# A change to a kernel

A Trainium2 kernel in Tile. Each change is traced through the code before it is run; then its result is given, and at the end why.

## The inputs

From the reference program:

~~~python
kernel_name = 'mk_conv_preact_d4_conv_nhwc128_8b66a7'
~~~

The reference program's inputs, by name, type and shape:

~~~text
x: float32 [4, 128, 128, 128]
L0_conv_w_off: float32 [72, 128]
L0_conv_b_off: float32 [72]
L0_conv_w_def: float32 [128, 128, 3, 3]
L1_conv_W: float32 [9, 128, 128]
L2_conv_Wself: float32 [128, 128]
L2_conv_Wm: float32 [128, 128]
L2_conv_Wk: float32 [128, 128]
L3_conv_norm_g: float32 [128]
L3_conv_norm_b: float32 [128]
L3_conv_left_w: float32 [128, 128]
L3_conv_left_b: float32 [128]
L3_conv_right_w: float32 [128, 128]
L3_conv_right_b: float32 [128]
L3_conv_lgate_w: float32 [128, 128]
L3_conv_lgate_b: float32 [128]
L3_conv_rgate_w: float32 [128, 128]
L3_conv_rgate_b: float32 [128]
L3_conv_ogate_w: float32 [128, 128]
L3_conv_ogate_b: float32 [128]
L3_conv_onorm_g: float32 [128]
L3_conv_onorm_b: float32 [128]
L3_conv_to_out_w: float32 [128, 128]
L3_conv_to_out_b: float32 [128]
~~~

## The kernel

This version passes the check below. Parts that the changes do not touch are left out, as marked.

~~~python
from contextlib import ExitStack
from functools import partial
from itertools import chain
import concourse.bass as bass
import concourse.tile as tile
from concourse import mybir
from concourse.masks import make_identity
from concourse._compat import with_exitstack
F32 = mybir.dt.float32
I32 = mybir.dt.int32
BF16 = mybir.dt.bfloat16
AF = mybir.ActivationFunctionType
ALU = mybir.AluOpType
AX = mybir.AxisListType
PSUM = bass.MemoryType.PSUM
DRAM = bass.MemoryType.DRAM
P = 128
B = 4
S = 128
NG = 4
NK = 9
NL = NK * NG
CG = P // NG
GS = 4
NGN = P // GS
PADW = S + 2
GN_EPS = 1e-5
LN_EPS = 1e-5
TAPS = 9
NQ = 4
DQ = P // NQ
RY, RX = 3, 4
# ... lines 33 to 44 stand in the diff
    c = Consts()
    c.ident = pool.tile([P, P], F32, name="ident")
    make_identity(nc, c.ident)
    c.ones = pool.tile([P, P], F32, name="ones")
    nc.vector.memset(c.ones, 1.0)
# ... lines 50 to 56 left out
    nc.gpsimd.affine_select(
        out=gview, in_=gview, pattern=[[-GS, NGN], [0, GS]], compare_op=ALU.is_ge,
        fill=0.0, base=0, channel_multiplier=1,
    )
    nc.gpsimd.affine_select(
        out=gview, in_=gview, pattern=[[GS, NGN], [0, GS]], compare_op=ALU.is_ge,
        fill=0.0, base=GS - 1, channel_multiplier=-1,
# ... lines 64 to 67 left out
def scale_shift(nc, c, pool, mean, var, tag):
    std = pool.tile([P, 1], F32, name=f"std_{tag}")
    nc.scalar.activation(std, var, AF.Sqrt, bias=c.eps)
# ... lines 71 to 73 left out
    nc.vector.tensor_scalar(t, mean, s, -1.0, ALU.mult, ALU.mult)
    return std, s, t
def gn_free(nc, c, work, keep, psum, stats, tag):
# ... lines 77 to 85 left out
    nc.vector.tensor_tensor(d, mcol, mean_bc, ALU.subtract)
    nc.vector.tensor_tensor(d, d, d, ALU.mult)
    nc.vector.tensor_tensor(d, d, mv[:, :, 1], ALU.add)
    wide = work.tile([P, 2, NGN, GS], F32, name="gf_wide")
    nc.vector.tensor_copy(wide[:, 0], mcol.unsqueeze(2).to_broadcast([P, NGN, GS]))
    nc.vector.tensor_copy(wide[:, 1], d.unsqueeze(2).to_broadcast([P, NGN, GS]))
# ... lines 92 to 100 left out
def gn_part(nc, c, work, keep, psum, stats, tag):
# ... lines 102 to 108 left out
    nc.vector.tensor_tensor(d, mv[:, 0:1], mean, ALU.subtract)
    nc.vector.tensor_tensor(d, d, d, ALU.mult)
# ... lines 111 to 116 left out
def gn_steps(nc, c, work, keep, psum, stats, tag, got):
# ... lines 118 to 130 left out
    nc.vector.tensor_tensor(d, mcol, mean_bc, ALU.subtract)
    nc.vector.tensor_tensor(d, d, d, ALU.mult)
    nc.vector.tensor_tensor(d, d, mv[:, :, 1], ALU.add)
    wide = work.tile([P, 2, NGN, GS], F32, name="gf_wide")
    nc.vector.tensor_copy(wide[:, 0], mcol.unsqueeze(2).to_broadcast([P, NGN, GS]))
    nc.vector.tensor_copy(wide[:, 1], d.unsqueeze(2).to_broadcast([P, NGN, GS]))
# ... lines 137 to 144 left out
    mvp = work.tile([P, 2], F32, name="gf_mvp")
    nc.vector.tensor_copy(mvp, col)
    yield
    got.extend(scale_shift(nc, c, keep, mvp[:, 0:1], mvp[:, 1:2], tag))
    yield
# ... lines 150 to 156 stand in the diff
        ps_g = ctx.enter_context(tc.tile_pool(name="l0ps_g", bufs=1, space=PSUM))
        ps_t = ctx.enter_context(tc.tile_pool(name="l0ps_t", bufs=2, space=PSUM))
        ps_v = ctx.enter_context(tc.tile_pool(name="l0ps_v", bufs=2, space=PSUM))
        ps_c = ctx.enter_context(tc.tile_pool(name="l0ps_c", bufs=1, space=PSUM))
        woff = wp.tile([P, 2 * NL], F32, name="woff")
# ... lines 162 to 176 stand in the diff
            nc.vector.memset(mask, 1.0)
            nc.gpsimd.affine_select(
                out=mask, in_=mask, pattern=[[1, LANES]], compare_op=ALU.is_ge,
                fill=0.0, base=0, channel_multiplier=-NS,
            )
            nc.gpsimd.affine_select(
# ... lines 183 to 240 stand in the diff
                nc.scalar.dma_start(
                    t[0:NXB, 0:2].rearrange("x r s c -> x (r s c)"), zrow
                )
# ... lines 244 to 263 stand in the diff
        three = ctx.enter_context(tc.tile_pool(name="l0three", bufs=3))
# ... lines 265 to 271 stand in the diff
            for r in range(S // RC):
                for h in range(2):
                    xc = one.tile([P, RC, S // 2], F32, name="xhalf")
                    nc.sync.dma_start(
                        xc, x[b, :, r * RC : (r + 1) * RC, h * S // 2 : (h + 1) * S // 2]
                    )
                    for _ in range(4):
# ... lines 279 to 285 left out
        def count_at_once(b, stats):
            for r in range(S // RC):
                xc = three.tile([P, RC, S], F32, name="xc", tag="v")
                nc.sync.dma_start(xc, x[b, :, r * RC : (r + 1) * RC, :])
                for g in range(NGN):
                    nc.vector.bn_stats(stats[:, g, r, :], xc[:, :, g * GS : (g + 1) * GS])
        def scales_of(b, stats):
            got = []
            yield from gn_steps(nc, c, one, keep, ps_g, stats, "x", got)
            _, s, t = got
            across = ps_g.tile([2 * NL, 2, P], F32, name="st_ps", tag="gn_ps")
            for i, v in enumerate((s, t)):
                diag = one.tile([P, P], F32, name=f"diag_{i}")
                nc.vector.tensor_scalar(diag, c.ident, v, None, ALU.mult)
# ... lines 300 to 302 left out
            yield
            st = keep.tile([2 * NL, 2, P], F32, name="st")
            nc.vector.tensor_copy(st, across)
            koff = keep.tile([2 * NL, S], F32, name="koff")
            nc.vector.tensor_scalar(koff, st[:, 1], wsum, boff, ALU.mult, ALU.add)
# ... lines 308 to 348 stand in the diff
                yield
                off = one.tile([2 * NL, RO, S], F32, name="off")
                nc.vector.tensor_tensor(
                    off, po, st[:, 0].unsqueeze(1).to_broadcast([2 * NL, RO, S]), ALU.mult
                )
                nc.gpsimd.tensor_tensor(
# ... lines 355 to 369 stand in the diff
                            ranges[:, i, n : n + 1], flat, AX.X, (ALU.max, ALU.min)[i]
                        )
# ... lines 372 to 408 stand in the diff
            for g in range(NG):
                nc.sync.dma_start(
                    t[g * NS : (g + 1) * NS, :, g * CG : (g + 1) * CG],
                    tabs[b][0:NXB, RY * SX * j : RY * SX * j + NS, g * CG : (g + 1) * CG].rearrange(
                        "x l c -> l x c"
# ... lines 414 to 446 stand in the diff
                    start=True, stop=True,
                )
            return vp
# ... lines 450 to 464 stand in the diff
        def finish(b, y0, y1, pc, xr, stats):
            y = y0
            while y < y1:
                r = y % RC
                if r == 0:
                    chunk[b] = two.tile([P, RC, S], F32, name="x1c")
                n = min(RC - r, y1 - y)
                nc.vector.scalar_tensor_tensor(
                    chunk[b][:, r : r + n, :], pc[:, y - y0 : y - y0 + n, :], 0.0,
# ... lines 474 to 476 left out
                if y % RC == 0:
                    to_count.extend(
                        (stats[:, g, y // RC - 1, :], chunk[b][:, :, g * GS : (g + 1) * GS])
                        for g in range(NGN)
                    )
                    nc.sync.dma_start(x1[b, :, y - RC : y, :], chunk[b])
        def count(n):
            for _ in range(min(n, len(to_count))):
                nc.vector.bn_stats(*to_count.pop(0))
        def convolved(b, y0, y1, terms, stats, first, each):
            n = y1 - y0
            xr = one.tile([P, RY, S], F32, name="xres")
            nc.sync.dma_start(xr[:, 0:n], x[b, :, y0:y1, :])
            pc = ps_c.tile([P, RY, S], F32, name="conv_ps")
            todo = [(term, kx) for term in terms for kx in range(3)]
            for m, ((ky, at, v, k0, r0, r1), kx) in enumerate(todo):
# ... lines 493 to 499 stand in the diff
            yield
            finish(b, y0, y1, pc, xr, stats)
        def terms_of(j, before, now):
            if j == 0:
                return 0, 1, [(2, 0, now, 6, 2, 3), (1, 0, now, 3, 1, 2), (0, 0, now, 0, 0, 1)]
            return RY * j - 2, RY * j + 1, [
# ... lines 506 to 508 left out
        blocks = [(b, j) for b in range(B) for j in range(NYB)]
        norms = [None] * B
        ready = [0] * B
        beside = {"now": None, "norms": [], "rows": 0, "count": iter(())}
# ... lines 513 to 516 left out
        def counting(b):
            stats = one.tile([P, NGN, S // RC, 6], F32, name="stats0")
            yield from count_of(b, stats)
            beside["norms"].append(scales_of(b, stats))
        def step():
            if beside["now"] is None:
                b, y0 = divmod(beside["rows"], S)
                if beside["norms"]:
# ... lines 525 to 531 stand in the diff
                next(beside["now"])
            except StopIteration:
                beside["now"] = None
# ... lines 535 to 542 stand in the diff
        rows_in, spreads, tentss, ms = {}, {}, {}, {}
        made = [0, 0, 0]
# ... lines 545 to 561 stand in the diff
        def load_row(n):
# ... lines 563 to 569 stand in the diff
        for n in range(3):
            load_group(n)
        count_at_once(0, stats)
        for _ in scales_of(0, stats):
            pass
        load_row(0)
        load_row(1)
        pixel_tiles = {0: load_pixels(*blocks[0])}
        for k in range(NK + 2):
            advance(0, k + 1)
            advance(1, k)
            advance(2, k - 1)
        vps, before, convs, stats = None, None, iter(()), None
        for n, (b, j) in enumerate(blocks):
            load_row(n + 2)
            if n + 1 < len(blocks):
                pixel_tiles[n + 1] = load_pixels(*blocks[n + 1])
            pix = pixel_tiles.pop(n)
            m = ms.pop(n).rearrange("p k r c -> p (k r) c")
            end = j + 1 == NYB
            if end:
                me = one.tile([LANES, 3, PADW], F32, name="me")
                ends = [None] * 3
            v = three.tile([P, NK, RY, PADW], F32, name="v")
            vk = v.rearrange("p k r c -> p (k r) c")
            for i in range(NG_X):
                unit = n * NG_X + i
                if vps is not None:
                    keep_samples(*vps)
                advance(0, target(unit + 2))
                next(convs, None)
                vps = sample(m, pix, i, NK * RY), vk, i, NK * RY
                advance(1, target(unit + 1))
                advance(2, target(unit))
# ... lines 604 to 614 stand in the diff
                    next(beside["count"], None)
                elif b + 1 < B:
                    beside["count"] = counting(b + 1)
            for _ in convs:
                pass
            if j == 0:
                if b:
                    count(len(to_count))
                    beside["norms"].append(x1_norm(b - 1, stats))
                stats = one.tile([P, NGN, S // RC, 6], F32, name="stats1")
            if not end:
                convs = convolved(b, *terms_of(j, before, v), stats, 6 if j else 9, 2)
            else:
                keep_samples(*vps)
                vps = None
                ve = one.tile([P, 3, 1, PADW], F32, name="ve")
                vek = ve.rearrange("p k r c -> p (k r) c")
                for i in range(NG_X):
                    keep_samples(sample(me, pix, i, 3), vek, i, 3)
# ... lines 634 to 641 left out
        for _ in convs:
            pass
        count(len(to_count))
        beside["norms"].append(x1_norm(B - 1, stats))
        while step():
            pass
        ends = wp.tile([2 * NL, 2], F32, name="ends")
        nc.vector.tensor_reduce(ends[:, 0:1], ranges[:, 0], AX.X, ALU.max)
        nc.vector.tensor_reduce(ends[:, 1:2], ranges[:, 1], AX.X, ALU.min)
        most = wp.tile([2 * NL, 1], F32, name="most")
        nc.vector.scalar_tensor_tensor(most, ends[:, 1:2], -1.0, ends[:, 0:1], ALU.mult, ALU.max)
# ... lines 653 to 656 left out
        row = wp.tile([1, 1], F32, name="most_row")
        nc.vector.tensor_reduce(row, most_ps, AX.X, ALU.max)
        nc.vector.tensor_scalar(row, row, 1.0, None, ALU.is_gt)
        far = small.tile([1, 1], I32, name="far")
        nc.vector.tensor_copy(far, row)
        return norms, far
def deform_general(tc, c, norms, x, w_off, b_off, w_def, x1, imgs):
    nc = tc.nc
    RC = 16
    RB = 4
    YB = 8
    with ExitStack() as ctx:
        wp = ctx.enter_context(tc.tile_pool(name="l0w", bufs=1))
        keep = ctx.enter_context(tc.tile_pool(name="l0keep", bufs=2))
        one = ctx.enter_context(tc.tile_pool(name="l0one", bufs=1))
        two = ctx.enter_context(tc.tile_pool(name="l0two", bufs=2))
        three = ctx.enter_context(tc.tile_pool(name="l0three", bufs=3))
        ps_g = ctx.enter_context(tc.tile_pool(name="l0ps_g", bufs=1, space=PSUM))
        ps_i = ctx.enter_context(tc.tile_pool(name="l0ps_i", bufs=1, space=PSUM))
        ps_o = ctx.enter_context(tc.tile_pool(name="l0ps_o", bufs=1, space=PSUM))
        ps_t = ctx.enter_context(tc.tile_pool(name="l0ps_t", bufs=3, space=PSUM))
        ps_c = ctx.enter_context(tc.tile_pool(name="l0ps_c", bufs=2, space=PSUM))
        woff = wp.tile([P, 2 * NL], F32, name="woff")
        nc.scalar.dma_start(woff, w_off)
        wdef = wp.tile([P, NK, P], F32, name="wdef")
        nc.scalar.dma_start(wdef, w_def)
        base = wp.tile([P, 2, 3, 3, NG], F32, name="base")
        basei = wp.tile([P, 2, 3, 3, NG], I32, name="basei")
        nc.gpsimd.iota(
            basei[:, 0], pattern=[[1, 3], [0, 3], [0, NG]], base=0, channel_multiplier=0
        )
        nc.gpsimd.iota(
            basei[:, 1], pattern=[[0, 3], [1, 3], [0, NG]], base=0, channel_multiplier=1
        )
        nc.vector.tensor_copy(base, basei)
        base = base.rearrange("p d i j g -> p (d i j g)")
        boff = wp.tile([P, 2 * NL], F32, name="boff")
        nc.scalar.dma_start(boff, b_off.partition_broadcast(P))
        nc.vector.tensor_tensor(base, base, boff, ALU.add)
        rowi = wp.tile([P, S], I32, name="rowi")
        nc.gpsimd.iota(rowi, pattern=[[1, S]], base=0, channel_multiplier=0)
        row = wp.tile([P, S], F32, name="row")
        nc.vector.tensor_copy(row, rowi)
        groupi = wp.tile([P, NK, NG], I32, name="groupi")
        nc.gpsimd.iota(
            groupi, pattern=[[0, NK], [PADW, NG]], base=0, channel_multiplier=0
# ... lines 703 to 716 left out
        def norm_and_table(b):
# ... lines 718 to 724 left out
            _, s, t = gn_free(nc, c, one, keep, ps_g, stats, "x")
# ... lines 726 to 729 left out
            table = imgs[b].rearrange("(y x) (k e) -> x y k e", x=PADW, k=2)
            def block():
                return three.tile([P, YB, NG, 2, CG], F32, name="pair")
            def put(tile_, y, n):
                src = tile_[:, 0:n].rearrange("p y g k e -> p (y g) (k e)")
                rows = slice(y * NG, (y + n) * NG)
# ... lines 736 to 739 left out
            for y0 in range(0, S, YB):
                xr = two.tile([P, YB, S], F32, name="xrows")
                nc.sync.dma_start(xr, x[b, :, y0 : y0 + YB, :])
                after = block()
# ... lines 744 to 746 left out
                for h in range(0, YB, 4):
                    pt = ps_i.tile([P, 4, NG, CG], F32, name="img_ps")
# ... lines 749 to 768 left out
        def samples(b, y0, s, koff, xr):
# ... lines 770 to 792 left out
            at = two.tile([P, RB, NL], F32, name="at")
# ... lines 794 to 808 left out
        for _ in norm_and_table(0):
            pass
        for b in range(B):
# ... lines 812 to 814 left out
            for y0 in range(0, S, RB):
# ... lines 816 to 820 left out
                pc = ps_c.tile([P, RB, S], F32, name="conv_ps")
                for i in range(RB):
# ... lines 823 to 842 left out
                    for k in range(0, NK, 3):
                        pt = ps_t.tile([P, 3, S], F32, name="val_ps")
# ... lines 845 to 852 left out
                r0 = y0 % RC
# ... lines 854 to 869 left out
def scan_layer(tc, c, small, x1, w, norms, x2T):
    nc = tc.nc
    RB = 4
    PAD = TAPS // 2
    WP = S + 2 * PAD
    HB = B // 2
# ... lines 876 to 879 left out
    with ExitStack() as ctx:
        wp = ctx.enter_context(tc.tile_pool(name="l1w", bufs=1))
        two = ctx.enter_context(tc.tile_pool(name="l1two", bufs=2))
        three = ctx.enter_context(tc.tile_pool(name="l1three", bufs=3))
        ps_x = ctx.enter_context(tc.tile_pool(name="l1ps_x", bufs=4, space=PSUM))
        ps_c = ctx.enter_context(tc.tile_pool(name="l1ps_c", bufs=4, space=PSUM))
        wt = wp.tile([P, TAPS, P], F32, name="wconv")
        nc.scalar.dma_start(wt, w.rearrange("k i o -> i k o"))
        carry = [
            [wp.tile([P, HB, WP], F32, name=f"carry_{i}_{h}") for h in range(2)] for i in range(2)
# ... lines 890 to 893 left out
        def rows(y0):
# ... lines 895 to 910 left out
        ready = {0: turned(chunks[0], 0)}
        for y in range(S):
# ... lines 913 to 920 left out
            if y:
                for h in range(2):
                    pc = ps_c.tile([P, HB, S], F32, name="conv1_ps")
                    for k in range(TAPS):
                        nc.tensor.matmul(
                            pc, lhsT=wt[:, k, :], rhs=old[h][:, :, k : k + S],
# ... lines 927 to 941 left out
            if i == RB - 1:
# ... lines 943 to 949 left out
                part = two.tile([P, B, S], F32, name="part")
# ... lines 951 to 954 left out
def message_and_triangle(tc, c, x2T, counted, w2, w3, out):
# ... lines 956 to 961 left out
    with ExitStack() as ctx:
        wp = ctx.enter_context(tc.tile_pool(name="l3w", bufs=1))
# ... lines 964 to 987 left out
        with tc.tile_pool(name="l3prep", bufs=1) as prep, tc.tile_pool(
# ... lines 989 to 1024 left out
        one = ctx.enter_context(tc.tile_pool(name="l3one", bufs=1))
        two = ctx.enter_context(tc.tile_pool(name="l3two", bufs=2))
        ps_s = ctx.enter_context(tc.tile_pool(name="l3ps_s", bufs=2, space=PSUM))
        ps_a = ctx.enter_context(tc.tile_pool(name="l3ps_a", bufs=4, space=PSUM))
        ps_b = ctx.enter_context(tc.tile_pool(name="l3ps_b", bufs=2, space=PSUM))
        for b in range(B):
# ... lines 1031 to 1033 left out
            _, _, s2, t2 = gn_part(nc, c, two, two, ps_s, stats2[:, b], "x2")
# ... lines 1035 to 1092 left out
            for q in range(NQ):
# ... lines 1094 to 1096 left out
                for j0 in range(0, S, 4):
# ... lines 1098 to 1113 left out
                    nc.gpsimd.tensor_tensor(
                        right[:, j0 : j0 + 4, :], pre[:, :, DQ : 2 * DQ], sig[:, :, DQ:], ALU.mult
                    )
                for d0 in range(0, DQ, 4):
                    pt = ps_b.tile([P, 4, S], F32, name="tri_ps", tag="ps_b")
                    for d in range(4):
                        nc.tensor.matmul(
                            pt[:, d], lhsT=right[:, :, d0 + d], rhs=left[:, :, d0 + d],
                            start=True, stop=True,
                        )
                    nc.scalar.copy(left[:, :, d0 : d0 + 4], pt.rearrange("p d j -> p j d"))
                prod.append(left)
            gcols = slice(NQ * 4 * DQ, NP_)
            for j0 in range(0, S, JB):
# ... lines 1128 to 1134 left out
                nc.vector.tensor_scalar(mu, mu, 1.0 / P, None, ALU.mult)
                cen = two.tile([P, JB, P], F32, name="cen")
                for q in range(NQ):
                    nc.vector.tensor_tensor(
                        cen[:, :, q * DQ : (q + 1) * DQ], prod[q][:, j0 : j0 + JB, :],
                        mu.unsqueeze(2).to_broadcast([P, JB, DQ]), ALU.subtract,
# ... lines 1141 to 1145 left out
                nc.scalar.activation(rs, rs, AF.Sqrt, bias=c.eps, scale=1.0 / P)
                nc.vector.reciprocal(rs, rs)
                gate = one.tile([P, JB, P], F32, name="gate")
                for h in range(0, JB, 4):
# ... lines 1150 to 1155 left out
                    for j in range(4):
                        jj = j0 + h + j
                        nc.vector.scalar_tensor_tensor(
                            gate[:, h + j], pg[:, j], rstd[:, jj : jj + 1], pbias[:, gcols],
                            ALU.mult, ALU.add,
                        )
                nc.scalar.activation(gate, gate, AF.Sigmoid)
                for j in range(JB):
                    nc.vector.scalar_tensor_tensor(
                        cen[:, j], cen[:, j], rs[:, j : j + 1], og, ALU.mult, ALU.mult
                    )
                nc.gpsimd.tensor_tensor(
                    cen, cen, ob.unsqueeze(1).to_broadcast([P, JB, P]), ALU.add
                )
                nc.vector.tensor_tensor(cen, cen, gate, ALU.mult)
                res = two.tile([P, JB, P], F32, name="res")
                for h in range(0, JB, 4):
                    pt = ps_b.tile([P, 4, P], F32, name="gT_ps", tag="ps_b")
                    for j in range(4):
                        nc.tensor.transpose(pt[:, j], cen[:, h + j], c.ident)
                    gT = two.tile([P, 4, P], F32, name="gT")
                    nc.scalar.copy(gT, pt)
# ... lines 1178 to 1183 left out
                    nc.vector.tensor_tensor(
                        res[:, h : h + 4], po, lastb.unsqueeze(1).to_broadcast([P, 4, P]), ALU.add
# ... lines 1186 to 1188 left out
def tile_preact_convs(ctx: ExitStack, tc: tile.TileContext, x, w_off, b_off, w_def, w_conv,
                      wself_T, wm_T, wk_T, *rest):
    nc = tc.nc
    *w3, out = rest
    cpool = ctx.enter_context(tc.tile_pool(name="consts", bufs=1))
    small = ctx.enter_context(tc.tile_pool(name="small", bufs=1))
    dram = ctx.enter_context(tc.tile_pool(name="dram", bufs=1, space=DRAM))
    c = make_consts(nc, cpool)
# ... lines 1197 to 1205 stand in the diff
    norms, far = deform_layer(tc, c, small, x, w_off, b_off, w_def, x1, tabs, offs)
    with tc.If(nc.values_load(far, min_val=0, max_val=1) > 0):
        deform_general(tc, c, norms, x, w_off, b_off, w_def, x1, imgs)
    counted = scan_layer(tc, c, small, x1, w_conv, norms, x2T)
    message_and_triangle(tc, c, x2T, counted, (wself_T, wm_T, wk_T), w3, out)
_L3 = ["norm_g", "norm_b", "left_w", "left_b", "right_w", "right_b", "lgate_w", "lgate_b",
       "rgate_w", "rgate_b", "ogate_w", "ogate_b", "onorm_g", "onorm_b", "to_out_w", "to_out_b"]
def kernel(**inputs):
# ... lines 1214 to 1219 left out
    laid = {
        "x": a["x"],
        "w_off": a["L0_conv_w_off"].reshape(NG, NK, 2, P).transpose(3, 2, 1, 0).reshape(P, 2 * NL),
        "b_off": a["L0_conv_b_off"].reshape(NG, NK, 2).transpose(2, 1, 0).reshape(1, 2 * NL),
        "w_def": a["L0_conv_w_def"].reshape(P, P, NK).transpose(1, 2, 0),
# ... lines 1225 to 1239 left out
    args.append(
        nc.dram_tensor("out_0_dram", (B, S, S, P), F32, kind="ExternalOutput").ap()
# ... lines 1242 to 1246 left out
~~~

## The check

Each version is built for the chip and then run in the instruction-level simulator with its race detector on. The run must end, and the outputs must be finite and agree with the reference within bounds. A version can fail by a data race, a semaphore race, a deadlock, NaN or inf, wrong values, a read of memory that it has not written, or a refusal by the build. The simulator fills memory that was never written with NaN and refuses most reads of bytes that still belong to an earlier tile. Tile gives a tile its slot at its first write; tiles of one tag take their slots in the order in which the code first writes them, while other ready work may be reordered; a deadlock over slots is found when the kernel is built.

## Change 1, to the kernel above

~~~diff
--- before.py
+++ after.py
@@ -33,12 +33,14 @@
 SY, SX = RY + 2, RX + 2
 NS = SY * SX
 LANES = NS * NG
-NXB = S // RX
-NG_X = NXB // 4
+NXB = S // RX + 1
+NG_X = S // RX // 4
 NYB = S // RY + 1
 NSPLIT = 3
-NPAR = (NK + 1) // 2
-OW = PADW + 2
+NPART = 2 * NSPLIT
+OW = S + 4
+OH = S + 6
+NROW = OH * OW
 class Consts:
     pass
 def make_consts(nc, pool):
@@ -150,7 +152,9 @@
 def deform_layer(tc, c, small, x, w_off, b_off, w_def, x1, tabs, offs):
     nc = tc.nc
     RC = 16
+    RP = 8
     RO = 4
+    NROWS = 1 + NG * NPART
     NB = RY * PADW
     with ExitStack() as ctx:
         wp = ctx.enter_context(tc.tile_pool(name="l0w", bufs=1))
@@ -162,15 +166,14 @@
         nc.scalar.dma_start(woff, w_off)
         boff = wp.tile([2 * NL, 1], F32, name="boff")
         nc.scalar.dma_start(boff, b_off.rearrange("o n -> n o"))
-        wneg = wp.tile([P, NK, P], F32, name="wneg")
-        nc.scalar.dma_start(wneg, w_def)
-        nc.vector.tensor_scalar(wneg, wneg, -1.0, None, ALU.mult)
+        wdef = wp.tile([P, NK, P], F32, name="wdef")
+        nc.scalar.dma_start(wdef, w_def)
         wsum_ps = ps_g.tile([2 * NL, 1], F32, name="wsum_ps", tag="gn_ps")
         nc.tensor.matmul(wsum_ps, lhsT=woff, rhs=c.ones[:, 0:1], start=True, stop=True)
         wsum = wp.tile([2 * NL, 1], F32, name="wsum")
         nc.vector.tensor_copy(wsum, wsum_ps)
         ranges = wp.tile([2 * NL, 2, B * S // RO], F32, name="ranges")
-        spread = wp.tile([P, LANES], BF16, name="spread")
+        spread = wp.tile([P, RX, P], BF16, name="spread")
         nc.vector.memset(spread, 0.0)
         with tc.tile_pool(name="l0prep", bufs=1) as prep:
             mask = prep.tile([NG, LANES], F32, name="mask")
@@ -183,58 +186,47 @@
                 out=mask, in_=mask, pattern=[[-1, LANES]], compare_op=ALU.is_ge,
                 fill=0.0, base=NS - 1, channel_multiplier=NS,
             )
-            mask16 = prep.tile([NG, LANES], BF16, name="mask16")
-            nc.vector.tensor_copy(mask16, mask)
-            ones16 = prep.tile([1, LANES], BF16, name="ones16")
-            nc.vector.memset(ones16, 1.0)
-            placei = prep.tile([1, 2, LANES], I32, name="placei")
-            nc.gpsimd.iota(
-                placei[:, 0], pattern=[[0, NG * SY], [-1, SX]], base=0, channel_multiplier=0
-            )
-            nc.gpsimd.iota(
-                placei[:, 1], pattern=[[0, NG], [-1, SY], [0, SX]], base=0, channel_multiplier=0
-            )
-            place16 = prep.tile([1, 2, LANES], BF16, name="place16")
-            nc.vector.tensor_copy(place16, placei)
+            mask = mask.rearrange("p (g y x) -> p g y x", y=SY, x=SX)
+            picks = prep.tile([NG, 2, 3, RX, LANES], BF16, name="picks")
+            nc.vector.memset(picks, 0.0)
+            for d in range(2):
+                for place in range(RX):
+                    for after, factors in ((-1, (-1, 1, 0)), (0, (1, -2, 1)), (1, (0, 1, 0))):
+                        at = place + 1 + after
+                        if at >= (SX, SY)[d]:
+                            continue
+                        for i, f in enumerate(factors):
+                            to = picks[:, d, i, place].rearrange(
+                                "p (g y x) -> p g y x", y=SY, x=SX
+                            )
+                            to, of = (
+                                (v[:, :, :, at] if d == 0 else v[:, :, at]) for v in (to, mask)
+                            )
+                            if i == 2 and f:
+                                nc.vector.memset(to, 1.0)
+                            elif f:
+                                nc.vector.tensor_scalar(to, of, float(f), None, ALU.mult)
             for q in range(4):
                 p0 = 32 * q
-                nc.sync.dma_start(spread[p0 : p0 + 1, :], ones16)
-                nc.sync.dma_start(spread[p0 + 1 : p0 + 2, :], place16[:, q // 2, :])
-                for n in range(NSPLIT):
-                    p1 = p0 + 2 + n * NG
-                    nc.sync.dma_start(spread[p1 : p1 + NG, :], mask16)
-            bx = prep.tile([P, OW], I32, name="bx")
-            nc.gpsimd.iota(
-                bx[:, 0:S], pattern=[[0, NXB], [1, RX]], base=1, channel_multiplier=0
-            )
-            nc.gpsimd.iota(bx[:, S:OW], pattern=[[1, OW - S]], base=RX + 1, channel_multiplier=0)
-            by = prep.tile([P, RY + 1], I32, name="by")
-            nc.gpsimd.iota(by, pattern=[[1, RY + 1]], base=1, channel_multiplier=0)
-            def moving(name, taps, rows, first):
+                nc.scalar.dma_start(
+                    spread[p0 : p0 + 1, :, 0:LANES], picks[0:1, q // 2, 2]
+                )
+                for n in range(NPART):
+                    p1 = p0 + 1 + n
+                    nc.scalar.dma_start(
+                        spread[p1 : p0 + NROWS : NPART, :, 0:LANES], picks[:, q // 2, n // NSPLIT]
+                    )
+            def moving(name, taps, rows):
                 t = wp.tile([P, taps, rows, OW], BF16, name=name)
                 nc.vector.memset(t, 0.0)
                 for q in range(4):
-                    p0 = 32 * q
-                    nc.vector.memset(t[p0 : p0 + 2], 1.0)
-                    if q < 2:
-                        nc.vector.tensor_copy(
-                            t[p0 : p0 + 1].rearrange("p k r c -> p (k r) c"),
-                            bx[p0 : p0 + 1].unsqueeze(1).to_broadcast([1, taps * rows, OW]),
-                        )
-                    else:
-                        for k in range(taps):
-                            nc.vector.tensor_copy(
-                                t[p0 : p0 + 1, k],
-                                by[p0 : p0 + 1, first : first + rows].unsqueeze(2).to_broadcast(
-                                    [1, rows, OW]
-                                ),
-                            )
+                    nc.vector.memset(t[32 * q : 32 * q + 1], 1.0)
                 return t
-            places = [moving(f"places_{i}", NPAR, RY, 0) for i in range(3)]
-            last = moving("places_last", 2, 1, RY)
+            parts_of = [moving(f"parts_of_{i}", 6, RY) for i in range(3)]
+            last = moving("parts_of_last", 2, 1)
             zrow = prep.tile([NXB, 2 * SX * P], F32, name="zrow")
             nc.vector.memset(zrow, 0.0)
-            zoff = prep.tile([NSPLIT * NG, 2 * OW], BF16, name="zoff")
+            zoff = prep.tile([NL * NSPLIT, 2, 4 * OW], BF16, name="zoff")
             nc.vector.memset(zoff, 0.0)
             for b in range(B):
                 t = tabs[b].rearrange("x (r s) c -> x r s c", s=SX)
@@ -244,20 +236,19 @@
                 nc.scalar.dma_start(
                     t[0:NXB, S + 2 : S + 3].rearrange("x r s c -> x (r s c)"), zrow[:, 0 : SX * P]
                 )
-                for r0 in range(0, S, NXB):
-                    nc.scalar.dma_start(
-                        t[0:1, 2 + r0 : 2 + r0 + NXB, 0:2].rearrange("x r s c -> (x r) (s c)"),
-                        zrow[:, 0 : 2 * P],
-                    )
-                for k in range(NK):
-                    ky = k // 3
-                    for d in range(2):
-                        o = offs[b][d, k % 2, :, k // 2]
-                        if ky < 2:
-                            n = 2 - ky
-                            nc.scalar.dma_start(o[:, (PADW - n) * OW :], zoff[:, 0 : n * OW])
-                        if ky > 0:
-                            nc.scalar.dma_start(o[:, 0 : ky * OW], zoff[:, 0 : ky * OW])
+                for r0 in range(0, S, NXB - 1):
+                    for xb, s0, n in ((0, 0, 2), (NXB - 1, 2, RX)):
+                        nc.scalar.dma_start(
+                            t[xb : xb + 1, 2 + r0 : 1 + r0 + NXB, s0 : s0 + n].rearrange(
+                                "x r s c -> (x r) (s c)"
+                            ),
+                            zrow[0 : NXB - 1, 0 : n * P],
+                        )
+                o = offs[b].rearrange("(p h) c -> p h c", p=NL * NSPLIT)
+                for h in range(2):
+                    o2 = o[:, 2 * h : 2 * h + 2]
+                    nc.scalar.dma_start(o2[:, :, 0 : 2 * OW], zoff[:, :, 0 : 2 * OW])
+                    nc.scalar.dma_start(o2[:, :, (S + 2) * OW :], zoff)
         keep = ctx.enter_context(tc.tile_pool(name="l0keep", bufs=2))
         one = ctx.enter_context(tc.tile_pool(name="l0one", bufs=1))
         two = ctx.enter_context(tc.tile_pool(name="l0two", bufs=2))
@@ -265,7 +256,7 @@
         pixels = [wp.tile([P, NXB, P], F32, name=f"pixels_{i}") for i in range(2)]
         for t in pixels:
             nc.vector.memset(t, 0.0)
-        parts = wp.tile([2 * NL, NSPLIT, RC * OW + 4], BF16, name="parts")
+        parts = wp.tile([2 * NL, NPART, RP, OW], BF16, name="parts")
         nc.vector.memset(parts, 0.0)
         scales = {}
         def count_of(b, stats):
@@ -308,41 +299,35 @@
             scales[b] = (s, t, st, koff)
             yield
         loaded = {}
-        to_store = []
         def load_group(n):
             if n not in loaded and n < B * S // RO:
                 b, y = n * RO // S, n * RO % S
                 loaded[n] = three.tile([P, RO, S], F32, name="xin")
                 nc.sync.dma_start(loaded[n], x[b, :, y : y + RO, :])
-        def store(n):
-            for _ in range(min(n, len(to_store))):
-                to_store.pop(0)()
         def prepared(b, y0):
             s, t, st, koff = scales[b]
             table = tabs[b].rearrange("x (r s) c -> x r s c", s=SX)
-            for h in range(0, RC, RO):
+            for h in range(0, RP, RO):
                 n = (b * S + y0 + h) // RO
                 load_group(n)
                 load_group(n + 1)
                 load_group(n + 2)
                 xc = loaded.pop(n)
-                if h % (2 * RO) == 0:
+                if h == 0:
                     rows = one.tile([P, 2 * RO, P], F32, name="rows")
                 pt = ps_g.tile([P, RO, P], F32, name="img_ps", tag="gn_ps")
                 for i in range(RO):
                     nc.tensor.transpose(pt[:, i], xc[:, i, :], c.ident)
                 yield
-                h0 = h % (2 * RO)
-                nc.scalar.activation(rows[:, h0 : h0 + RO], pt, AF.Identity, bias=t, scale=s)
-                if h0:
-                    r0 = 2 + y0 + h - RO
+                nc.scalar.activation(rows[:, h : h + RO], pt, AF.Identity, bias=t, scale=s)
+                if h + RO == RP:
                     for q in range(RX):
                         src = rows[q:S:RX]
-                        nc.sync.dma_start(table[0:NXB, r0 : r0 + 2 * RO, q + 2, :], src)
-                        if q >= 2:
-                            nc.sync.dma_start(
-                                table[1 : NXB + 1, r0 : r0 + 2 * RO, q - 2, :], src
-                            )
+                        for x0, at in ((0, q + 2), (1, q - 2)):
+                            if at >= 0:
+                                nc.sync.dma_start(
+                                    table[x0 : x0 + NXB - 1, 2 + y0 : 2 + y0 + RP, at, :], src
+                                )
                 yield
                 po = ps_g.tile([2 * NL, RO, S], F32, name="off_ps", tag="gn_ps")
                 nc.tensor.matmul(po, lhsT=woff, rhs=xc, start=True, stop=True)
@@ -355,15 +340,11 @@
                     off, off, koff.unsqueeze(1).to_broadcast([2 * NL, RO, S]), ALU.add
                 )
                 yield
-                if h == 0:
-                    store(len(to_store))
                 flat = off.rearrange("p r c -> p (r c)")
                 rest = one.tile([2 * NL, RO, S], F32, name="rest")
                 left = off
                 for i in range(NSPLIT):
-                    part = parts[:, i, h * OW : (h + RO) * OW].rearrange(
-                        "p (r c) -> p r c", c=OW
-                    )[:, :, 2 : S + 2]
+                    part = parts[:, i, h : h + RO, 2 : S + 2]
                     nc.scalar.copy(part, left)
                     if i < 2:
                         nc.vector.tensor_reduce(
@@ -372,37 +353,40 @@
                     if i + 1 < NSPLIT:
                         nc.gpsimd.tensor_tensor(rest, left, part, ALU.subtract)
                         left = rest
+                    nc.vector.scalar_tensor_tensor(
+                        parts[:, NSPLIT + i, h : h + RO, 2 : S + 2], off, 0.0, part,
+                        ALU.is_gt, ALU.mult,
+                    )
                     yield
-            def store_tap(k, d):
-                ky, kx = k // 3 - 1, k % 3 - 1
-                r0 = (y0 + ky + 1) * OW
-                p0 = d * NL + k * NG
-                nc.sync.dma_start(
-                    offs[b][d, k % 2, :, k // 2, r0 : r0 + RC * OW].rearrange(
-                        "(n g) c -> g n c", g=NG
-                    ),
-                    parts[p0 : p0 + NG, :, 1 - kx : 1 - kx + RC * OW],
-                )
-                if (k, d) == (NK - 1, 1):
-                    ready[b] = y0 + RC
-            to_store.extend(partial(store_tap, k, d) for k in range(NK) for d in range(2))
-        def load_places(b, j):
-            t = places[(b * NYB + j) % 3]
-            for q in range(4):
-                n = NPAR - q % 2
-                nc.sync.dma_start(
-                    t[32 * q + 2 : 32 * q + 2 + NSPLIT * NG, 0:n].rearrange("p k r c -> p k (r c)"),
-                    offs[b][1 - q // 2, q % 2, :, 0:n, j * RY * OW : (j + 1) * RY * OW],
-                )
-            if j + 1 == NYB:
-                for q in range(4):
-                    n = 2 - q % 2
+            at = (y0 + 2) * OW
+            nc.sync.dma_start(
+                offs[b].rearrange("(l n) c -> l n c", n=NPART)[:, :, at : at + RP * OW],
+                parts.rearrange("l n r c -> l n (r c)"),
+            )
+            ready[b] = y0 + RP
+        def load_parts(t, b, j, rows, taps):
+            for d in range(2):
+                for kx in range(3):
+                    p0 = 64 * (1 - d) + 32 * (kx // 2) + 1
+                    k0 = kx % 2 * len(taps)
+                    first = ((d * 3 + taps[0]) * 3 + kx) * NG * NPART
                     nc.sync.dma_start(
-                        last[32 * q + 2 : 32 * q + 2 + NSPLIT * NG, 0:n].rearrange(
+                        t[p0 : p0 + NROWS - 1, k0 : k0 + len(taps)].rearrange(
                             "p k r c -> p k (r c)"
                         ),
-                        offs[b][1 - q // 2, q % 2, :, 3 : 3 + n, (PADW - 1) * OW :],
-                    )
+                        bass.AP(
+                            offs[b].tensor,
+                            offs[b].offset
+                            + first * NROW + (RY * j + 2 - taps[0]) * OW + 2 - kx,
+                            [[NROW, NROWS - 1], [3 * NG * NPART * NROW - OW, len(taps)],
+                             [1, rows * OW]],
+                        ),
+                    )
+        def load_offsets(b, j):
+            t = parts_of[(b * NYB + j) % 3]
+            load_parts(t, b, j, RY, (0, 1, 2))
+            if j + 1 == NYB:
+                load_parts(last, b, NYB, 1, (2,))
             return t
         def load_pixels(b, j):
             t = pixels[(b * NYB + j) % 2]
@@ -414,33 +398,36 @@
                     ),
                 )
             return t
-        def spread_offsets(par, src, k, rows):
+        def spread_offsets(src, kx, slot, rows, first):
             tp = ps_t.tile([P, 2, 512], F32, name="t_ps")
             n = rows * PADW
-            for d in range(2):
-                p0 = 64 * d + 32 * par
+            for i in range(RX):
+                p0 = 32 * (kx // 2)
                 nc.tensor.matmul(
-                    tp[0:LANES, d, 0:n].rearrange("p (r c) -> p r c", c=PADW),
-                    lhsT=spread[p0 : p0 + 14, :],
-                    rhs=src[p0 : p0 + 14, k, :, 0:PADW], start=True, stop=True,
-                )
+                    tp[:, 0, 0:n].rearrange("p (r c) -> p r c", c=PADW)[:, :, i:PADW:RX],
+                    lhsT=spread[p0 : p0 + NROWS, i, :],
+                    rhs=src[p0 : p0 + NROWS, slot, :, i:PADW:RX], start=True, stop=True,
+                )
+                if i < rows:
+                    p0 += 64
+                    nc.tensor.matmul(
+                        tp[:, 1, i * PADW : (i + 1) * PADW],
+                        lhsT=spread[p0 : p0 + NROWS, first + i, :],
+                        rhs=src[p0 : p0 + NROWS, slot, i, 0:PADW], start=True, stop=True,
+                    )
             return tp, n
         def tents(tp, n):
-            d = three.tile([LANES, 2, NB], F32, name="dist")
-            nc.scalar.activation(d[:, :, 0:n], tp[0:LANES, :, 0:n], AF.Abs)
-            nc.scalar.activation(d[:, 0, 0:n], d[:, 0, 0:n], AF.Relu, bias=1.0, scale=-1.0)
-            return d, n
-        def product(m, d, n, engine):
-            nc.vector.tensor_scalar(
-                d[:, 1, 0:n], d[:, 1, 0:n], 1.0, 1.0, ALU.min, ALU.subtract
-            )
-            engine.tensor_tensor(m, d[:, 1, 0:n], d[:, 0, 0:n], ALU.mult)
+            tent = three.tile([LANES, NB], F32, name="tent")
+            nc.scalar.copy(tent[:, 0:n], tp[0:LANES, 0, 0:n])
+            return tp, tent, n
+        def product(m, tp, tent, n):
+            nc.vector.tensor_tensor(m, tp[0:LANES, 1, 0:n], tent[:, 0:n], ALU.mult)
         def sample(m, pix, i, rows):
             n = rows * RX
             vp = ps_v.tile([P, 4 * n + 2 * rows], F32, name="v_ps")
-            for h in range(4):
+            for h in range(4 if i + 1 < NG_X else 5):
                 xb = 4 * i + h
-                w = RX + 2 if xb + 1 == NXB else RX
+                w = RX if h < 4 else 2
                 nc.tensor.matmul(
                     vp[:, h * n : h * n + rows * w].rearrange("p (k c) -> p k c", c=w),
                     lhsT=pix[0:LANES, xb, :], rhs=m[:, :, RX * xb : RX * xb + w],
@@ -450,15 +437,15 @@
         def keep_samples(vp, v, i, rows):
             n = rows * RX
             c0 = 4 * RX * i
-            full = 4 if i + 1 < NG_X else 3
-            nc.vector.tensor_copy(
-                v[:, :, c0 : c0 + full * RX].rearrange("p k (h c) -> p k h c", c=RX),
-                vp[:, 0 : full * n].rearrange("p (h k c) -> p k h c", h=full, c=RX),
-            )
-            if full < 4:
+            to = v[:, :, c0 : c0 + 4 * RX].rearrange("p k (h c) -> p k h c", c=RX)
+            of = vp[:, 0 : 4 * n].rearrange("p (h k c) -> p k h c", h=4, c=RX)
+            if i % 2:
+                nc.scalar.copy(to, of)
+            else:
+                nc.vector.tensor_copy(to, of)
+            if i + 1 == NG_X:
                 nc.vector.tensor_copy(
-                    v[:, :, c0 + full * RX :],
-                    vp[:, full * n :].rearrange("p (k c) -> p k c", c=RX + 2),
+                    v[:, :, c0 + 4 * RX :], vp[:, 4 * n :].rearrange("p (k c) -> p k c", c=2)
                 )
         chunk = {}
         to_count = []
@@ -493,7 +480,7 @@
                 if m >= first and (m - first) % each == 0:
                     yield
                 nc.tensor.matmul(
-                    pc[:, at : at + r1 - r0, :], lhsT=wneg[:, 3 * ky + kx, :],
+                    pc[:, at : at + r1 - r0, :], lhsT=wdef[:, 3 * ky + kx, :],
                     rhs=v[:, k0 + kx, r0:r1, kx : kx + S],
                     start=m == 0, stop=m + 1 == len(todo),
                 )
@@ -525,7 +512,7 @@
                     beside["now"] = beside["norms"].pop(0)
                 elif b < B and b in scales:
                     beside["now"] = prepared(b, y0)
-                    beside["rows"] += RC
+                    beside["rows"] += RP
                 else:
                     return False
             try:
@@ -535,8 +522,7 @@
             return True
         def need(b, row):
             while ready[b] <= min(row, S - 1):
-                store(len(to_store))
-                if ready[b] <= min(row, S - 1) and not step():
+                if not step():
                     next(beside["count"], None)
         DONE = [1, 2, 3, 5, 6, 7, 8, 9]
         assert len(DONE) == NG_X
@@ -545,17 +531,15 @@
         def advance(stage, upto):
             while made[stage] < min(upto, NK * len(blocks)):
                 n, k = divmod(made[stage], NK)
+                ky, kx = divmod(k, 3)
                 if stage == 0:
-                    spreads[n, k] = spread_offsets(k % 2, rows_in[n], k // 2, RY)
+                    spreads[n, k] = spread_offsets(rows_in[n], kx, kx % 2 * 3 + ky, RY, 0)
                 elif stage == 1:
                     tentss[n, k] = tents(*spreads.pop((n, k)))
                 else:
                     if k == 0:
                         ms[n] = two.tile([LANES, NK, RY, PADW], F32, name="m")
-                    product(
-                        ms[n][:, k].rearrange("p r c -> p (r c)"), *tentss.pop((n, k)),
-                        nc.gpsimd if k % 2 else nc.vector,
-                    )
+                    product(ms[n][:, k].rearrange("p r c -> p (r c)"), *tentss.pop((n, k)))
                 made[stage] += 1
         def target(unit):
             return NK * (unit // NG_X + 1) + DONE[unit % NG_X]
@@ -563,7 +547,7 @@
             if n < len(blocks):
                 b, j = blocks[n]
                 need(b, RY * j + 2)
-                rows_in[n] = load_places(b, j)
+                rows_in[n] = load_offsets(b, j)
         order = {getattr(mybir.EngineType, e) for e in ("PE", "Activation", "DVE", "Pool", "SP")}
         ctx.enter_context(tc.manual_schedule(engines=order))
         stats = one.tile([P, NGN, S // RC, 6], F32, name="stats0")
@@ -604,11 +588,10 @@
                 if end and i < 6:
                     kx = i // 2
                     if i % 2 == 0:
-                        ends[kx] = spread_offsets(kx % 2, last, kx // 2, 1)
+                        ends[kx] = spread_offsets(last, kx, kx % 2, 1, RY)
                     else:
-                        product(me[:, kx, :], *tents(*ends[kx]), nc.vector)
+                        product(me[:, kx, :], *tents(*ends[kx]))
                 count(6)
-                store(3)
                 for _ in range(2 if ready[b] < min(S, RY * j + 26) else 1):
                     step()
                 if not (j == 0 and i == 0):
@@ -1197,9 +1180,9 @@
     imgs = [
         dram.tile([PADW * NG * PADW, 4 * CG], F32, name=f"img_{b}") for b in range(B)
     ]
-    tabs = [dram.tile([NXB + 1, (S + 3) * SX, P], F32, name=f"tab_{b}") for b in range(B)]
+    tabs = [dram.tile([NXB, (S + 3) * SX, P], F32, name=f"tab_{b}") for b in range(B)]
     offs = [
-        dram.tile([2, 2, NSPLIT * NG, NPAR, PADW * OW], BF16, name=f"off_{b}") for b in range(B)
+        dram.tile([2 * NL * NPART, NROW], BF16, name=f"off_{b}") for b in range(B)
     ]
     x1 = dram.tile([B, S, S, S], F32, name="x1")
     x2T = dram.tile([B, P, S, S], F32, name="x2T")
~~~

### Trace

1. Hunks in order.
   - Constants: NXB=33, NG_X=8, NPART=6, OW=132, OH=134, NROW=17688; RX=4, RY=3, LANES=120 stay.
   - `RP = 8`, `NROWS` = 25. `wneg` becomes `wdef`, unnegated.
   - `spread` becomes [128,4,128], filled from `picks`; `places_*` becomes `parts_of_*` [128,6,3,132].
   - Zeroing of `tabs` and `offs` is re-cut; `parts` is [72,6,8,132].
   - `prepared` handles 8 rows with one store; `to_store`/`store` go away.
   - `load_parts` reads through a hand-built `bass.AP`.
   - `spread_offsets` issues 7 matmuls for three rows into `t_ps`; `tents` copies one half; `product` reads the other half straight from PSUM.
   - `sample` and `keep_samples` are re-cut, with odd `i` on ScalarE.
   - The `offs` shape changes. The pool `l0ps_t`, `bufs=2`, is not in the diff.

2. Weights. For offset o within ±1 the tents are -o+max(o,0), 1+o-2max(o,0) and max(o,0). The factors `(-1, 1, 0)`, `(1, -2, 1)`, `(0, 1, 0)` over (part, positive part, one) give exactly these. Both factors are now positive, so the unnegated `wdef` agrees. Larger offsets still go to `far`.

3. Spread rows. `spread[p1 : p0 + NROWS : NPART]` with p0=0: n=0 gives 1,7,13,19; n=5 gives 6,12,18,24. Four rows each match `picks`' four partitions. Row 1+6g+n equals the `offs` order l·6+n. At y place 3, `at`=5 is skipped since SY=5, as it must be for the final row.

4. Does `load_parts` address the right taps? Channel l = d·36+(3ky+kx)·4+g; `first` is 24((3d+0)·3+kx). The ky step is 72·NROW-OW, one offset row earlier per ky. Start column 2-kx gives x=c-kx, and start row 3j+2-ky gives y=R-ky. d=0 (rows) lands at partition 64, where `picks` index 1 (y) sits. The destination is [24,3,396], as is the source. Addresses close.

5. Can the 396-element run touch unwritten DRAM? With kx=0 it ends two elements into the next row. `load_row(0)` overruns into row 3 and `load_row(1)` into row 6, both inside the first 8 stored rows; `load_row(2)` covers 6..8 and overruns into 9, with `ready` then 16. The first run that ends on a stored boundary is row 23 (j=7), loaded at j=5, when up to two `step()` per unit have carried preparation well past 24. The last, j=42, ends in rows that `zoff` clears (130..133). Columns 130 and 131 are never read by `0:PADW`. Not a failure.

6. Zeroing. `offs` is 432=108·4 rows; two writes of [108,2,264] and [108,2,528] fit `zoff`. In `tabs`, block 0 slots 0..1 and block 32 slots 2..5 are cleared; the stores fill x0=0 at q+2 and x0=1 at q-2. Every cell has a writer.

7. Engine legality. `product` has one PSUM input (`tp`) and one SBUF input (`tent`), within the one-PSUM-tensor limit the Trainium skill gives for VectorE. Matmul outputs are at most 396 columns in one bank; the interleaved `start=True` writes use disjoint columns and none accumulates. PSUM: `t_ps` 2 banks × 2, `ps_v` 486 columns = 1 bank × 2, `ps_g` 1, `ps_c` 1: total 8, full.

8. Lifetime of `t_ps`. Before, `tents` read both halves on ScalarE, so a slot was free after stage 1. Now `return tp, tent, n` keeps the tile until `product` at stage 2. With two slots, spread K must wait for product K-2. Is that still compatible with the issue order? The code enters `tc.manual_schedule(engines=order)` with PE, Activation, DVE, Pool and SP, so per-engine order is taken as the written order.

9. Prologue. k=2: spread 2 waits for product 0, which is written later but on DVE and needs only spread 0 and tent 0. It can run, and so can every later k. The prologue leaves `made` = [11,10,9]. An overhang of one is harmless there.

10. Main loop. The targets for units 0..5 are 10, 11, 12, 14, 15, 16.
    - Unit 0: `advance(0, target(2))` makes spread 11, waiting for product 9, which unit 0 issues. Its DVE predecessors do not need spread 11.
    - Unit 1: `advance(0, target(3))` makes spreads 12 and 13. Spread 13 needs product 11, but unit 1's `advance(2, target(unit))` stops after product 10; product 11 is unit 2's.
    - Unit 2: `advance(0, target(4))` makes spread 14, which reuses tile 12's slot and needs product 12. Unit 2 issues only product 11; 12 and 13 come in unit 3.

11. Does anything on DVE before product 12 need PE work behind spread 14? In unit 2, after spread 14, PE gets `sample(m, pix, 2, ...)`. Unit 3 opens with `keep_samples(*vps)` for i=2; `if i % 2` is false, so it is `nc.vector.tensor_copy(to, of)` on DVE, ahead of product 12. The loop is: spread 14 (PE) waits for product 12 (DVE); product 12 stands behind the DVE copy of sample 2; that copy waits for sample 2 (PE); sample 2 stands behind spread 14. This closes on itself.

12. Could unit 1 already lock? Keep of sample 1 is odd, hence ScalarE, and tent 11 is ahead of it, so that path is open. A `step()` pair in unit 1 that issues a PE operation and its DVE reader could close it earlier, for instance `po` and `off`. Either way the kind is the same. In the old code spread 14 waited only for tent 12, which unit 2 itself issues on ScalarE, with nothing behind spread 14 in its way.

13. Forecast. Arithmetic, addressing, zeroing and bank sizes hold. The fault is the extended life of `t_ps` over two slots against a pipeline whose `DONE` list skips from 3 to 5: it is met in the first block on every run and should appear as a slot deadlock when the kernel is built. The remaining doubt is whether `manual_schedule` holds DVE strictly to the written order.

Verdict before the run: it deadlocks (chance of passing: 10 in 100).

### Result

The version deadlocked.

~~~text
DeadlockException: Deadlock detected!
Tile t_ps_946 (needed by I-947, InstMatmult from kernel.py::406) is waiting for a slot of tag 't_ps' (without tag= or offset=, a tile's tag is its name) of pool 'l0ps_t' (bufs=2); all of that tag's slots are held by t_ps_911, t_ps_938.
Tile xin_1018 (needed by I-1019, InstDMACopy from kernel.py::306) is waiting for a slot of tag 'xin' (without tag= or offset=, a tile's tag is its name) of pool 'l0three' (bufs=3); all of that tag's slots are held by xin_844, xin_869, xin_928.
If the tiles on a line above must be live at the same time, raise bufs= for their tag or give some of them another tag.
  line 1226, in kernel: with _tile.TileContext(nc) as tc:
~~~

## Trying a fix

Steps 8, 10 and 11 found it: t_ps_946 waits while t_ps_911 and t_ps_938 hold both `t_ps` slots for later products; the xin_1018 line likely follows. PSUM is full, so issue order must change. `ends` holds a third tile across units, the same slip.

~~~diff
--- before.py
+++ after.py
@@ -534,4 +534,6 @@
                 ky, kx = divmod(k, 3)
                 if stage == 0:
+                    advance(1, made[0] - 1)
+                    advance(2, made[0] - 1)
                     spreads[n, k] = spread_offsets(rows_in[n], kx, kx % 2 * 3 + ky, RY, 0)
                 elif stage == 1:
@@ -574,5 +576,4 @@
             if end:
                 me = one.tile([LANES, 3, PADW], F32, name="me")
-                ends = [None] * 3
             v = three.tile([P, NK, RY, PADW], F32, name="v")
             vk = v.rearrange("p k r c -> p (k r) c")
@@ -586,10 +587,8 @@
                 advance(1, target(unit + 1))
                 advance(2, target(unit))
-                if end and i < 6:
-                    kx = i // 2
-                    if i % 2 == 0:
-                        ends[kx] = spread_offsets(last, kx, kx % 2, 1, RY)
-                    else:
-                        product(me[:, kx, :], *tents(*ends[kx]))
+                if end and i < 3:
+                    advance(1, made[0] - 1)
+                    advance(2, made[0] - 1)
+                    product(me[:, i, :], *tents(*spread_offsets(last, i, i % 2, 1, RY)))
                 count(6)
                 for _ in range(2 if ready[b] < min(S, RY * j + 26) else 1):
~~~

Product K-2 is now written before spread K, and each end spread finds at most one pipeline tile outstanding and is consumed at once. Every `t_ps` wait therefore points backwards in the written order. No tile grows. Block n+2's first product still follows block n's last sample, so two `m` slots suffice. The remaining risk is a fault that the deadlock hid, in the hand-built access pattern or its two-element overrun. Chance of passing: 77 in 100.

The patched version passed the check.

The run confirms that the reordered version builds and passes, though the patched version was not run on a chip. The patch cures the fault and keeps the direct PSUM read. It gives up some room between stages, and the unit between an end spread and its product. The `advance` lines and the `ends` lines were not tested apart, so the `ends` part is not proven needed.

"Steps 8, 10 and 11 found it" misnames the cycle met: the build stops at spread 13, and the cycle closes through `po` and `off`, named in step 12. "issue order must change" is too strong: copying both halves to SBUF would also free the slot early, space permitting.

## Why change 1 failed

The rule comes from the code and the message: an in-order engine must not reach a tile whose slot is freed only by an instruction that waits on work queued behind that tile. Before the change `tents` read both halves on ScalarE, which freed the slot after stage 1.

Each pipeline spread has seven matmuls, and the waiting tile comes directly after the second held one. Only unit 1's `advance(0, target(3))` fits: it writes spreads 12 and 13. Spread 13 needs product 11, written in unit 2. Unit 0's two `step()` calls end after the transposes and the `rows` activation. Unit 1's two therefore issue the `po` matmul, behind spread 13 on PE, then `nc.vector.tensor_tensor(off, po, ...)`, ahead of product 11 on DVE. Product 11 stands behind `off`, `off` waits for `po`, and `po` stands behind spread 13.

On a chip. The build stops while the instructions are being ordered, so no program exists and nothing reaches a chip.

The trace in hindsight. Steps 8, 10 and 12 decided it. The cycle ranked first, spread 14 against the copy of sample 2, exists in the written order but is not the one met, since the build stops one spread earlier. Step 12 named the pair that closes it, "`po` and `off`", only as a possibility; following unit 0's two `step()` calls would have made it certain.

Step 7 is false in "at most 396 columns": `po` is RO·S = 512 columns, which still fits one bank. The result settles step 13's doubt: the written order of `manual_schedule` did produce a deadlock. The spread-14 cycle is also absent from the patched version, where product 12 is written before spread 14.

To carry over. When a change makes a later stage the last reader of a tile, in PSUM or in SBUF, recount that tag's slots against how far the first stage runs ahead in each unit under a manual schedule, and include the side work, such as `step()`, interleaved on the same engines.
